# A change to a kernel

A Trainium2 kernel in raw Bass. Each change is traced through the code before it is run; then its result is given, and at the end why.

## The inputs

From the reference program:

~~~python
kernel_name = 'mk_prb_d2_jaxref_r8_5f08c1'
~~~

The reference program's inputs, by name, type and shape:

~~~text
L0_attn_x: float32 [1, 2048, 256]
L0_attn_Wqk: float32 [256, 256]
L0_attn_bqk: float32 [256]
L0_attn_Wv: float32 [256, 256]
L0_attn_bv: float32 [256]
L0_attn_Wu: float32 [256, 256]
L0_attn_bu: float32 [256]
L0_attn_Wo: float32 [256, 256]
L0_attn_bo: float32 [256]
L0_attn_ln_g: float32 [256]
L0_attn_ln_b: float32 [256]
L0_ffn_router_weight: float32 [8, 256]
L0_ffn_sh_gate: float32 [1024, 256]
L0_ffn_sh_up: float32 [1024, 256]
L0_ffn_sh_down: float32 [256, 1024]
L0_ffn_r_gate: float32 [128, 256]
L0_ffn_r_up: float32 [128, 256]
L0_ffn_r_down: float32 [256, 128]
L1_attn_W_q: float32 [256, 256]
L1_attn_W_dkv: float32 [64, 256]
L1_attn_W_uk: float32 [256, 64]
L1_attn_W_uv: float32 [256, 64]
L1_attn_W_o_w: float32 [256, 256]
L1_attn_W_o_b: float32 [256]
L1_ffn_gate_w: float32 [704, 256]
L1_ffn_up_w: float32 [704, 256]
L1_ffn_down_w: float32 [256, 704]
L1_ffn_gate_s: float32 [704]
L1_ffn_up_s: float32 [704]
L1_ffn_down_s: float32 [256]
~~~

## The kernel

This version passes the check below. Parts that the changes do not touch are left out, as marked.

~~~python
from contextlib import ExitStack
import concourse.bass as bass
from concourse import mybir
F32 = mybir.dt.float32
F32R = mybir.dt.float32r
BF16 = mybir.dt.bfloat16
ALU = mybir.AluOpType
ACT = mybir.ActivationFunctionType
AX_X = mybir.AxisListType.X
P = 128
T = 2048
D = 256
HEADS = 16
DH = D // HEADS
BLK = 512
NB = T // BLK
TPB = BLK // P
KD = D // P
INTER = 1024
MS = INTER // P
M0 = MS + 1
NR = 8
LAT = 64
M1 = 6
EPS = 1e-5
PAIRS = HEADS // 2
STACK = 3 * DH
QK_SCALE = 1.0 / DH ** 0.5
HI, LO = 0, 1
PASSES = ((HI, HI), (HI, LO), (LO, HI))
NEG = -1e30
LEAD, LAG = 6, 2
RAW1 = KD * 512 + KD * 264 + KD * D + 2 * KD * M0 * P + M0 * D
RAW2 = KD * D + KD * 2 * LAT + 2 * D + 2 * KD * M1 * P + M1 * D + KD * D
def tally(plan, signals):
    count, table = {}, {}
    for step in plan:
        for name, n in signals[step[0]]:
            count[name] = count.get(name, 0) + n
            table[name, step] = count[name]
    return table
def stage1_plan():
    plan = [("ln", 0), ("w", 0), ("w", 1), ("T", 0, 0), ("T", 0, 1), ("wp", 2), ("w", 3), ("w", 4), ("w", 5), ("xb", 0)]
    for b in range(NB):
        for i in range(TPB):
            plan.append(("proj", TPB * b + i))
            plan += [("ffn", b, 2 * i), ("ffn", b, 2 * i + 1)]
            if i == 1 and b + 1 < NB:
                plan += [("ln", b + 1), ("xb", b + 1)]
        plan += [("ffn", b, MS), ("comb", b)]
        if b + 1 < NB:
            plan.append(("T", b + 1, 0))
        plan.append(("kv", b))
        if b + 1 < NB:
            plan.append(("T", b + 1, 1))
        plan += [("down", TPB * b + i) for i in range(TPB)]
    return plan
SIGNALS1 = {
    "w": [("w_hi", 1), ("w_lo", 1)],
    "wp": [("w_hi", 1), ("wp_lo", 1)],
    "ln": [("stats", TPB), ("aggr", TPB), ("vareps", 1), ("rstd", 1), ("ln_done", TPB)],
    "xb": [("xb_done", 1)],
    "T": [("T_done", 1), ("T_hi", 1), ("T_lo", 1)],
    "proj": [("proj_done", 1), ("z_done", 2), ("top_done", 1), ("zrelu", 1), ("act_z", 2), ("q_done", 1), ("zt", 1), ("quv", 2)],
    "ffn": [("gu_done", 1), ("tanh_done", 1), ("w_done", 1), ("h_raw", 1), ("h_hi", 1), ("h_lo", 1)],
    "kv": [("kv_done", 1)],
    "comb": [("gap", 1), ("egap", 1), ("comb_step", 3)],
    "down": [("down_done", 1), ("routed", 1), ("res_done", 1)],
}
def stage2_plan():
    def a(b):
        return [[("qT", b, 0)], [("qT", b, 1)], [("out", b, 0)], [("out", b, 1)], [("oT", b, 0)], [("oT", b, 1)],
                [("wo", b, 0)], [("wo", b, 1), ("ln2", b), ("xb2", b)], [], [("xT", b, 0), ("xT", b, 1)]]
    plan = [("w2", 0), ("kvx",)] + [s for piece in a(0)[:2] for s in piece]
    rest = [("w2d",), ("w2", 1), ("w2", 2), ("w2", 3), ("w2", 4), ("w2p", 5), ("w2", 6), ("w2p", 7)]
    for piece in a(0)[2:]:
        plan += piece + rest[:1]
        rest = rest[1:]
    plan += rest
    for b in range(NB):
        own = [[("q", b, 0), ("q", b, 1), ("st", b, 0)], [("c", b)], [("f1", b, 0)], [("k", b, 0), ("k", b, 1), ("st", b, 1)],
               [("v", b, 0), ("v", b, 1)], [("f1", b, 1)], [("f1", b, 2)], [("f1", b, 3)], [("f1", b, 4)], [("f1", b, 5)],
               [("d1", b, 0), ("d1", b, 1)]]
        other = a(b + 1) if b + 1 < NB else []
        for k, piece in enumerate(own):
            plan += piece
            if k < len(other):
                plan += other[k]
    return plan
SIGNALS2 = {
    "w2": [("w2_hi", 1), ("w2_lo", 1)],
    "w2p": [("w2_hi", 1), ("w2p_lo", 1)],
    "w2d": [("scaled", 3)],
    "kvx": [("kv_raw", 1), ("kv_hi", 1), ("kv_lo", 1)],
    "qT": [("T2_done", 1), ("T2_hi", 1), ("T2_lo", 1)],
    "oT": [("T2_done", 1), ("T2_hi", 1), ("T2_lo", 1)],
    "xT": [("T2_done", 1), ("T2_hi", 1), ("T2_lo", 1)],
    "out": [("nat_done", 1), ("o_stats", 2), ("o_aggr", 2), ("o_eps", 1), ("o_rstd", 1), ("o_norm", 1),
            ("o_gate", 3), ("nat_free", 1)],
    "wo": [("nat_done", 1), ("nat_free", 1)],
    "ln2": [("stats2", TPB), ("aggr2", TPB), ("vareps2", 1), ("rstd2", 1), ("ln2_done", TPB)],
    "xb2": [("xb2_done", 1)],
    "q": [("col_done", 1), ("col_hi", 1), ("col_lo", 1)],
    "k": [("col_done", 1), ("col_hi", 1), ("col_lo", 1)],
    "c": [("col_done", 1), ("col_hi", 1), ("col_lo", 1)],
    "v": [("nat_done", 1), ("nat_free", 1)],
    "f1": [("gu2_done", 1), ("tanh2_done", 1), ("w2_done", 1), ("h2_raw", 1), ("h2_hi", 1), ("h2_lo", 1)],
    "st": [("staged", 16 * 6)],
    "d1": [("nat_done", 1), ("nat_free", 1)],
}
def stage3_plan():
    steps = [(j, p) for j in range(NB) for p in range(PAIRS)]
    maxima, ends, turn = [], [], []
    for s in steps:
        maxima.append(("ld", *s))
        for n, unit in enumerate((i, c) for i in range(TPB) for c in range(s[0] + 1)):
            maxima.append(("mx", *s, *unit))
            if n == 1:
                maxima += turn
        turn = [("mt", *s)]
        maxima.append(("mr", *s))
        ends.append(len(maxima) + 4)
    maxima += turn
    plan, done, products, extras = [], 0, [], []
    for n, s in enumerate(steps):
        count = TPB * (s[0] + 1)
        for kt in range(count):
            after = ends[n + 1] - ends[n] if n + 1 < len(steps) else 0
            goal = min(len(maxima), ends[n] + LEAD + kt * after // count)
            plan += maxima[done:goal]
            done = max(done, goal)
            plan.append(("sxd" if kt >= TPB * s[0] else "sx", *s, kt))
            products.append(("pv", *s, kt))
            if len(products) > LAG:
                step = products.pop(0)
                plan.append(step)
                if step[3] == TPB * (step[1] + 1) - 1:
                    plan.append(("cx", *step[1:3]))
                    extras.append(("ct", *step[1:3]))
                    if step[2] == PAIRS - 1:
                        extras += [(kind, step[1], i) for i in range(TPB) for kind in ("fa", "fb")]
                elif extras:
                    plan.append(extras.pop(0))
    plan += products + extras
    plan += [("cx", *steps[-1]), ("ct", *steps[-1])] + [(k, NB - 1, i) for i in range(TPB) for k in ("fa", "fb")]
    return plan
SIGNALS3 = {
    "ld": [],
    "mx": [("mx_done", 2), ("mx_red", 2)],
    "mr": [("m_all", 1)],
    "mt": [("m_turned", 1), ("m_neg", 1)],
    "sx": [("s_done", 1), ("p_exp", 1)],
    "sxd": [("s_done", 1), ("p_exp", 1), ("p_masked", 1)],
    "pv": [("pv_done", 1)],
    "cx": [("cx_out", 1)],
    "ct": [("cx_turned", 1), ("cx_rden", 1), ("cx_norm", 2)],
    "fa": [("fin_turned", 1), ("fin_hi", 1), ("fin_lo", 1)],
    "fb": [("fin_done", 1), ("fin_sum", 1)],
}
def build(nc, A, out):
    plan1, plan2, plan3 = stage1_plan(), stage2_plan(), stage3_plan()
    at1, at2, at3 = tally(plan1, SIGNALS1), tally(plan2, SIGNALS2), tally(plan3, SIGNALS3)
    def before(plan, step, kinds, n=1):
        where = plan.index(step)
        for s in reversed(plan[:where]):
            if s[0] in kinds:
                n -= 1
                if n == 0:
                    return s
        return None
    ctx = ExitStack()
    with ctx:
        def sb(name, shape, dt=F32, scope=ctx):
            return scope.enter_context(nc.sbuf_tensor(name, shape, dt))
# ... lines 175 to 197 left out
        bo0 = sb("bo0", [P, D], F32, s1)
        xT1 = sb("xT1", [P, 2, KD, BLK], F32R, s1)
        xn1 = sb("xn1", [P, TPB, D], F32, s1)
        z = sb("z", [P, 2, 776], F32, s1)
# ... lines 202 to 204 left out
        vn = sb("vn", [P, 2, TPB, D], F32, s1)
        tg1 = sb("tg1", [P, 2, BLK], F32, s1)
        hr1 = sb("hr1", [P, 2, BLK], F32, s1)
        raw1 = sb("raw1", [P, RAW1], F32, raw_scope)
        raw_scope.close()
        hT1 = sb("hT1", [P, 2, M0, BLK], F32R, s1)
        top = sb("top", [P, T // P, 8], F32, s1)
        gate = sb("gate", [P, 4, T // P], F32, s1)
# ... lines 213 to 217 left out
        wq1 = sb("wq1", [P, 2, KD, D], F32R, s2)
        wc1 = sb("wc1", [P, 2, KD, 2 * LAT], F32R, s2)
        wk1 = sb("wk1", [LAT, 2, D], F32R, s2)
        wv1 = sb("wv1", [LAT, 2, D], F32R, s2)
        wg1 = sb("wg1", [P, 2, KD, M1 * P], F32R, s2)
        wu1 = sb("wu1", [P, 2, KD, M1 * P], F32R, s2)
        wd1 = sb("wd1", [P, 2, M1, D], F32R, s2)
        ones_row = sb("ones_row", [HEADS, 2, P], F32, s2)
        gs1 = sb("gs1", [P, M1], F32, s2)
        us1 = sb("us1", [P, M1], F32, s2)
        gus1 = sb("gus1", [P, M1], F32, s2)
        ds1 = sb("ds1", [P, D], F32, s2)
        bo1 = sb("bo1", [P, D], F32, s2)
        qT2 = sb("qT2", [P, 2, KD, BLK], F32R, s2)
        xT2 = sb("xT2", [P, 2, KD, BLK], F32R, s2)
        on = sb("on", [P, TPB, D], F32, s2)
        cT = sb("cT", [P, 2, BLK], F32R, s2)
        tg2 = sb("tg2", [P, 2, BLK], F32, s2)
        hr2 = sb("hr2", [P, 2, BLK], F32, s2)
        raw2 = sb("raw2", [P, RAW2], F32, raw2_scope)
        raw2_scope.close()
        qks = sb("qks", [P, 2, 2, BLK], F32R, s2)
        hT2 = sb("hT2", [P, 2, M1, BLK], F32R, s2)
        s2.close()
        NSTK = 3
        ks = sb("ks", [P, NSTK, T], F32R, s23)
        qs = sb("qs", [P, NSTK, 2, BLK], F32R, s23)
        pr = sb("pr", [P, 4, 2, BLK], F32, s23)
        cmask = sb("cmask", [P, BLK], F32, s23)
        junk = sb("junk", [P, 2, BLK], BF16, s23)
        mxp = sb("mxp", [P, 2, 2 * TPB, NB], F32, s23)
        mall = sb("mall", [P, 2, 2 * TPB], F32, s23)
        mT = sb("mT", [2 * TPB, 2, P], F32R, s23)
        cxT = sb("cxT", [P, 2, 2 * P], F32, s23)
        rden = sb("rden", [P, 2, 2, 4], F32, s23)
        cx = sb("cx", [P, 2, TPB, D], F32, s23)
        fT = sb("fT", [P, 2, KD, P], F32R, s23)
        yo = sb("yo", [P, 2, D], F32, s23)
        s23.close()
        s12.close()
        bank = [ctx.enter_context(nc.psum_tensor(f"bank{i}", [P, 512], F32)) for i in range(4)]
        pairA = ctx.enter_context(nc.psum_tensor("pairA", [P, 2, 512], F32))
        pairB = ctx.enter_context(nc.psum_tensor("pairB", [P, 2, 512], F32))
        gu = [pairA, pairB]
        scr_q = nc.dram_tensor("scr_q", [HEADS, STACK + 1, T], F32, kind="Internal").ap()
        scr_k = nc.dram_tensor("scr_k", [HEADS, STACK + 1, T], F32, kind="Internal").ap()
        names = {n for sig in (SIGNALS1, SIGNALS2, SIGNALS3) for v in sig.values() for n, _ in v}
        names |= {"x_first", "x_rest", "z_bias_in", "qv_in", "gate_up_in", "down_in", "const_in", "mhalf_set",
                  "raw2_in", "vec2_in", "ones_set", "ones_stored", "vv_set", "cmask_in", "ln_halved", "ident_in", "slot_zero"}
        names |= {f"stack_in{i}" for i in range(NSTK)} | {f"{n}{i}" for n in ("m_row", "fin_stored") for i in range(2)}
        S = {n: ctx.enter_context(nc.semaphore(n)) for n in sorted(names)}
        def wait1(eng, name, step):
            eng.wait_ge(S[name], at1[name, step])
        def wait2(eng, name, step):
            eng.wait_ge(S[name], at2[name, step])
        def wait3(eng, name, step):
            eng.wait_ge(S[name], at3[name, step])
        def wait_stacks(eng, j, p):
            s = j * PAIRS + p
            eng.wait_ge(S[f"stack_in{s % NSTK}"], 64 * (s // NSTK + 1))
        def wait_row(eng, s):
            eng.wait_ge(S[f"m_row{s % 2}"], 32 * (s // 2 + 1))
        def last(plan, kinds):
            return before(plan + [("end",)], ("end",), kinds)
        def stage1_over(eng):
            for name, kinds in (("down_done", "down"), ("kv_done", "kv"), ("res_done", "down"), ("h_hi", "ffn"),
                                ("h_lo", "ffn"), ("act_z", "proj"), ("quv", "proj"), ("q_done", "proj"), ("egap", "comb")):
                wait1(eng, name, last(plan1, (kinds,)))
        def stage2_over(eng):
            for name, kinds in (("nat_done", "d1"), ("nat_free", "d1"), ("col_lo", "k"), ("T2_hi", "xT"), ("T2_lo", "xT"),
                                ("h2_hi", "f1"), ("h2_lo", "f1"), ("o_gate", "out"), ("staged", "st")):
                wait2(eng, name, last(plan2, (kinds,)))
        def product(pe, out, lhsT, rhs, n, start=True, stop=True):
            steps = [(k, a, b) for k in range(n) for a, b in PASSES]
            for i, (k, a, b) in enumerate(steps):
                mm = pe.matmul(out, lhsT(a, k), rhs(b, k), start=start and i == 0, stop=stop and i == len(steps) - 1)
            return mm
        def tiles(i, w=P):
            return slice(i * w, (i + 1) * w)
        def landing(raw, shapes):
            at, views = 0, []
            for k, n in shapes:
                views.append(raw[:, at:at + k * n].rearrange("p (k n) -> p k n", k=k))
                at += k * n
            return views
# ... lines 303 to 310 left out
        def halves2(i):
            if i in (2, 3):
                return raw2v[i][0:LAT, 0, :], split2[i][:, HI, :], split2[i][:, LO, :]
            return raw2v[i], split2[i][:, HI], split2[i][:, LO]
        bank_kv, bank_T, bank_n = bank[0], bank[1], bank[2:4]
        block = ctx.enter_context(nc.Block())
        @block.sync
        def _(sp):
# ... lines 319 to 355 left out
            sp.wait_ge(S["ones_stored"], 2 * 16 * (T // P))
            sp.dma_start(cmask[:], A["causal"]).then_inc(S["cmask_in"], 16)
            out_v = out.rearrange("(n p) d -> p n d", p=P)
            for step in plan3:
                if step[0] == "ld":
# ... lines 361 to 364 left out
                    else:
                        jj, pp = divmod(s - NSTK, PAIRS)
                        wait3(sp, "s_done", ("sxd", jj, pp, TPB * (jj + 1) - 1))
                    for e in range(2):
                        sp.dma_start(ks[64 * e:64 * e + STACK + 1, s % NSTK, 0:(j + 1) * BLK].bitcast(F32),
                                     scr_k[2 * p + e, :, 0:(j + 1) * BLK]).then_inc(S[f"stack_in{s % NSTK}"], 16)
                        sp.dma_start(qs[64 * e:64 * e + STACK + 1, s % NSTK, e, :].bitcast(F32),
                                     scr_q[2 * p + e, :, tiles(j, BLK)]).then_inc(S[f"stack_in{s % NSTK}"], 16)
                elif step[0] == "mt":
                    _, j, p = step
# ... lines 375 to 386 left out
        def _(pe):
            def turn(psum, src, i):
                return pe.transpose(psum, src, ident[:])
            pe.wait_ge(S["ident_in"], 16)
            for step in plan1:
                kind = step[0]
                if kind == "T":
                    _, b, k = step
                    wait1(pe, "ln_done", ("ln", b))
                    prev = before(plan1, step, ("T",))
                    if prev:
# ... lines 398 to 401 left out
                elif kind == "proj":
# ... lines 403 to 407 left out
                    if n:
                        wait1(pe, "z_done", ("proj", n - 1))
                    if b:
                        wait1(pe, "res_done", ("down", TPB * b - 1))
                    lhs = lambda a, k: xT1[:, a, k, tiles(i)]
                    product(pe, bank_n[0][:], lhs, lambda a, k: wqv[:, a, k, :], KD)
                    product(pe, bank_n[1][:, 0:264], lhs, lambda a, k: wur[:, a, k, :], KD).then_inc(S["proj_done"], 1)
                elif kind == "ffn":
                    _, b, m = step
                    f = b * M0 + m
                    if f == 0:
                        wait1(pe, "wp_lo", ("wp", 2))
                        wait1(pe, "w_lo", ("w", 3))
                    if f >= 2:
                        wait1(pe, "h_raw", ("ffn", *divmod(f - 2, M0)))
                    rhs = lambda a, k: xT1[:, a, k, :]
                    product(pe, gu[f % 2][:, 0, :], lambda a, k: wg[:, a, k, tiles(m)], rhs, KD)
                    product(pe, gu[f % 2][:, 1, :], lambda a, k: wup[:, a, k, tiles(m)], rhs, KD).then_inc(S["gu_done"], 1)
                elif kind == "kv":
                    b = step[1]
                    for i in range(TPB):
                        n = TPB * b + i
                        wait1(pe, "quv", ("proj", n))
                        wait1(pe, "q_done", ("proj", n))
                        for hf in range(2):
                            mm = pe.matmul(bank_kv[:, tiles(hf)], qn[:, n, tiles(hf)], vn[:, b % 2, i, tiles(hf)],
                                           start=(n == 0 and hf == 0), stop=(n == T // P - 1), skip_group_check=True)
                    mm.then_inc(S["kv_done"], 1)
                elif kind == "down":
                    n = step[1]
                    b, i = divmod(n, TPB)
                    wait1(pe, "h_lo", ("ffn", b, MS))
                    wait1(pe, "z_done", ("proj", TPB * b + TPB - 1))
                    if n == 0:
                        wait1(pe, "w_lo", ("w", 4))
# ... lines 443 to 449 left out
            for step in plan2:
# ... lines 451 to 464 left out
                elif kind in ("out", "wo", "v", "d1"):
# ... lines 466 to 482 left out
                    for t in range(2):
# ... lines 484 to 491 left out
                        elif kind == "v":
                            mm = product(pe, o[:, tiles(t, D)], lambda a, k: cT[0:LAT, a, tiles(i)],
                                         lambda a, k: wv1[:, a, :], 1)
                        else:
                            mm = product(pe, o[:, tiles(t, D)], lambda a, m: hT2[:, a, m, tiles(i)],
                                         lambda a, m: wd1[:, a, m, :], M1)
                    mm.then_inc(S["nat_done"], 1)
                elif kind in ("q", "c", "k"):
                    b = step[1]
                    prev = before(plan2, step, ("q", "c", "k"))
                    if prev:
                        wait2(pe, "col_lo", prev)
                    else:
                        wait2(pe, "kv_raw", ("kvx",))
                    rhs = lambda a, k: xT2[:, a, k, :]
# ... lines 507 to 510 left out
                    elif kind == "c":
                        wait2(pe, "w2_lo", ("w2", 1))
                        mm = product(pe, bank[0][:], lambda a, k: wc1[:, a, k, :], rhs, KD)
                    else:
                        wait2(pe, "col_lo", ("c", b))
                        wait2(pe, "w2_lo", ("w2", 2))
                        mm = product(pe, bank[0][:], lambda a, k: wk1[:, a, tiles(step[2])],
                                     lambda a, k: cT[0:LAT, a, :], 1)
                    mm.then_inc(S["col_done"], 1)
                elif kind == "f1":
                    _, b, m = step
                    f = b * M1 + m
                    if f == 0:
                        wait2(pe, "w2_lo", ("w2", 4))
                        wait2(pe, "w2p_lo", ("w2p", 5))
                    if f >= 2:
                        wait2(pe, "h2_raw", ("f1", *divmod(f - 2, M1)))
                    rhs = lambda a, k: xT2[:, a, k, :]
                    product(pe, gu[f % 2][:, 0, :], lambda a, k: wg1[:, a, k, tiles(m)], rhs, KD)
                    product(pe, gu[f % 2][:, 1, :], lambda a, k: wu1[:, a, k, tiles(m)], rhs, KD)\
                        .then_inc(S["gu2_done"], 1)
            stage2_over(pe)
            wait2(pe, "w2p_lo", ("w2p", 7))
            def misc_free(step):
                prev = before(plan3, step, ("mt", "ct", "fa", "fb"))
                if prev:
                    wait3(pe, {"mt": "m_neg", "ct": "cx_norm", "fa": "fin_lo", "fb": "fin_sum"}[prev[0]], prev)
            units = scores = 0
            for step in plan3:
                kind = step[0]
                if kind == "mx":
                    _, j, p, i, c = step
                    slot = (j * PAIRS + p) % NSTK
                    wait_stacks(pe, j, p)
                    w = BLK if c < j else (i + 1) * P
                    for e in range(2):
                        if units:
                            pe.wait_ge(S["mx_red"], 2 * units - 1 + e)
                        pe.matmul(bank_n[e][:, 0:w], qs[:, slot, e, tiles(i)], ks[:, slot, c * BLK:c * BLK + w],
                                  start=True, stop=True).then_inc(S["mx_done"], 1)
                    units += 1
                elif kind == "mt":
                    _, j, p = step
                    wait3(pe, "m_all", ("mr", j, p))
                    misc_free(step)
                    pe.transpose(bank[1][0:2 * TPB, 0:P], mall[:, (j * PAIRS + p) % 2, :], ident[:])\
                        .then_inc(S["m_turned"], 1)
                elif kind in ("sx", "sxd"):
                    _, j, p, kt = step
                    slot = (j * PAIRS + p) % NSTK
                    off = max(0, kt - TPB * j) * P
                    wait_row(pe, j * PAIRS + p)
                    if scores >= 2:
                        pe.wait_ge(S["p_exp"], scores - 1)
                    for e in range(2):
                        mm = pe.matmul(gu[scores % 2][:, e, off:], ks[:, slot, tiles(kt)], qs[:, slot, e, off:],
                                       start=True, stop=True)
                    mm.then_inc(S["s_done"], 1)
                    scores += 1
                elif kind == "pv":
                    _, j, p, kt = step
                    own = ("sxd" if kt >= TPB * j else "sx", j, p, kt)
                    g = at3["s_done", own] - 1
                    off = max(0, kt - TPB * j) * P
                    wait3(pe, "p_masked" if own[0] == "sxd" else "p_exp", own)
                    if kt == 0 and (j or p):
                        wait3(pe, "cx_out", before(plan3, step, ("cx",)))
                    todo = [(e, hf) for hf in range(2) for e in range(2) if off < (hf + 1) * 2 * P]
                    for e, hf in todo:
                        lo = max(off, hf * 2 * P)
                        c = 2 * e + hf
                        mm = pe.matmul(bank[0][32 * c:32 * c + 32, lo - hf * 2 * P:2 * P], vv[:, kt, 2 * p + e, :],
                                       pr[:, g % 4, e, lo:(hf + 1) * 2 * P], start=(kt == 0),
                                       stop=(kt == TPB * j + 2 * hf + 1))
                    mm.then_inc(S["pv_done"], 1)
                elif kind == "ct":
# ... lines 587 to 592 left out
                elif kind == "fa":
                    _, j, i = step
                    wait3(pe, "cx_norm", ("ct", j, PAIRS - 1))
                    misc_free(step)
                    for k in range(KD):
                        mm = pe.transpose(bank[1][:, tiles(k)], cx[:, j % 2, i, tiles(k)], ident[:])
                    mm.then_inc(S["fin_turned"], 1)
                elif kind == "fb":
                    _, j, i = step
                    wait3(pe, "fin_lo", ("fa", j, i))
                    misc_free(step)
                    product(pe, bank[1][:, 0:D], lambda a, k: fT[:, a, k, :], lambda a, k: wo1[:, a, k, :], KD)\
                        .then_inc(S["fin_done"], 1)
        @block.scalar
        def _(act):
            for step in plan1:
                kind = step[0]
                if kind in ("w", "wp"):
                    i = step[1]
                    act.wait_ge(S[arrived1[i][0]], arrived1[i][1])
                    act.activation(split1[i][:, HI], raw1v[i], ACT.Copy, scale=scale1[i]).then_inc(S["w_hi"], 1)
                elif kind == "T":
                    _, b, k = step
                    wait1(act, "T_done", step)
                    act.activation(xT1[:, HI, k, :], bank_T[:], ACT.Copy).then_inc(S["T_hi"], 1)
                elif kind == "proj":
                    n = step[1]
                    wait1(act, "z_done", step)
                    if n >= 2:
                        wait1(act, "quv", ("proj", n - 2))
                        wait1(act, "q_done", ("proj", n - 2))
                    act.activation(ez[:, n % 2, :], z[:, n % 2, 0:D], ACT.Exp).then_inc(S["act_z"], 1)
                    act.activation(tz[:, n % 2, :], z[:, n % 2, D:3 * D], ACT.Tanh, scale=0.5).then_inc(S["act_z"], 1)
                elif kind == "ffn":
                    _, b, m = step
                    f = b * M0 + m
                    wait1(act, "gu_done", step)
                    if f >= 2:
                        wait1(act, "h_raw", ("ffn", *divmod(f - 2, M0)))
                    act.activation(tg1[:, f % 2, :], gu[f % 2][:, 0, :], ACT.Tanh, scale=0.5).then_inc(S["tanh_done"], 1)
                    wait1(act, "h_raw", step)
                    if f == 0:
                        wait1(act, "w_lo", ("w", 5))
                        wait1(act, "wp_lo", ("wp", 2))
                    if b:
                        wait1(act, "down_done", ("down", TPB * b - 1))
                    act.activation(hT1[:, HI, m, :], hr1[:, f % 2, :], ACT.Copy).then_inc(S["h_hi"], 1)
                elif kind == "comb":
                    b = step[1]
                    wait1(act, "gap", step)
# ... lines 643 to 645 left out
            for step in plan2:
# ... lines 647 to 655 left out
                elif kind in ("qT", "oT", "xT"):
                    _, b, k = step
                    wait2(act, "T2_done", step)
                    to = xT2 if kind == "xT" else qT2
                    act.activation(to[:, HI, k, :], bank_T[:], ACT.Copy).then_inc(S["T2_hi"], 1)
                elif kind in ("q", "k"):
                    _, b, hf = step
# ... lines 663 to 688 left out
            for step in plan3:
# ... lines 690 to 707 left out
                elif kind == "cx":
# ... lines 709 to 711 left out
                    if s >= 2:
                        wait3(act, "cx_turned", ("ct", *divmod(s - 2, PAIRS)))
                    act.activation(cxT[:, p % 2, :], bank[0][:, 0:2 * P], ACT.Copy).then_inc(S["cx_out"], 1)
                elif kind == "fa":
# ... lines 716 to 723 left out
        def _(dve):
            def normalise(which, source, to, count, sems, waits):
                stats, aggr, eps, rs, done = sems
                for i in range(count):
# ... lines 728 to 735 left out
                for i in range(count):
                    dve.tensor_scalar(to(i), source(i), mvar[:, which, i, 0:1], rstd[:, which, i:i + 1],
                                      ALU.subtract, ALU.mult).then_inc(S[done[i]], 1)
            def low(out, raw, hi, sem, scale=1.0):
                if scale == 1.0:
                    dve.tensor_tensor(out, raw, hi, ALU.subtract).then_inc(S[sem], 1)
                else:
                    dve.scalar_tensor_tensor(out, raw, scale, hi, ALU.mult, ALU.subtract).then_inc(S[sem], 1)
            for step in plan1:
                kind = step[0]
                if kind == "ln":
# ... lines 747 to 749 left out
                    else:
                        dve.wait_ge(S["x_rest"], 32)
                        wait1(dve, "T_done", ("T", b - 1, 1))
                        wait1(dve, "ln_done", ("ln", b - 1))
                    normalise(0, lambda i: x[:, TPB * b + i, :], lambda i: xn1[:, i, :], TPB,
                              ("stats", "aggr", "vareps", "rstd", ["ln_done"] * TPB),
# ... lines 756 to 764 left out
                elif kind == "proj":
# ... lines 766 to 769 left out
                    if n >= 2:
                        wait1(dve, "quv", ("proj", n - 2))
                        wait1(dve, "q_done", ("proj", n - 2))
                    dve.tensor_tensor(z[:, n % 2, 0:512], bank_n[0][:], bias_z[:, 0:512], ALU.add).then_inc(S["z_done"], 1)
                    dve.tensor_tensor(z[:, n % 2, 512:776], bank_n[1][:, 0:264], bias_z[:, 512:776], ALU.add)\
                        .then_inc(S["z_done"], 1)
                    wait1(dve, "z_done", step)
                    dve.tensor_scalar(zr[:, n % 2, :], z[:, n % 2, 0:D], 0.0, -1.0, ALU.max, ALU.add)\
                        .then_inc(S["zrelu"], 1)
                    dve.max(top[:, n, :], z[:, n % 2, 768:776]).then_inc(S["top_done"], 1)
                    wait1(dve, "act_z", step)
                    wait1(dve, "zrelu", step)
                    dve.scalar_tensor_tensor(qn[:, n, :], ez[:, n % 2, :], 1.0, zr[:, n % 2, :], ALU.min, ALU.add)\
                        .then_inc(S["q_done"], 1)
                elif kind == "ffn":
# ... lines 785 to 787 left out
                    dve.scalar_tensor_tensor(tg1[:, f % 2, :], tg1[:, f % 2, :], 1.0, gu[f % 2][:, 0, :],
                                             ALU.add, ALU.mult).then_inc(S["w_done"], 1)
                    if f >= 2:
                        wait1(dve, "h_lo", ("ffn", *divmod(f - 2, M0)))
                    wait1(dve, "w_done", step)
                    dve.tensor_tensor(hr1[:, f % 2, :], gu[f % 2][:, 1, :], tg1[:, f % 2, :], ALU.mult)\
                        .then_inc(S["h_raw"], 1)
                elif kind == "comb":
                    b = step[1]
                    sl = tiles(b, TPB)
                    wait1(dve, "top_done", ("proj", TPB * b + TPB - 1))
                    dve.tensor_tensor(gate[:, 0, sl], top[:, sl, 1], top[:, sl, 0], ALU.subtract).then_inc(S["gap"], 1)
                    wait1(dve, "egap", step)
                    c0 = at1["comb_step", step] - 3
                    dve.tensor_scalar(gate[:, 2, sl], gate[:, 1, sl], 1.0, None, ALU.add).then_inc(S["comb_step"], 1)
                    dve.wait_ge(S["comb_step"], c0 + 1)
                    dve.reciprocal(gate[:, 2, sl], gate[:, 2, sl]).then_inc(S["comb_step"], 1)
# ... lines 805 to 807 left out
                elif kind == "down":
                    n = step[1]
                    b = n // TPB
                    wait1(dve, "down_done", step)
                    wait1(dve, "comb_step", ("comb", b))
                    wait1(dve, "xb_done", ("xb", b))
                    o = bank_n[n % 2]
                    dve.scalar_tensor_tensor(x[:, n, :], o[:, D:], gate[:, 3, n:n + 1], x[:, n, :], ALU.mult, ALU.add)\
                        .then_inc(S["routed"], 1)
                    wait1(dve, "routed", step)
                    dve.tensor_tensor(x[:, n, :], o[:, 0:D], x[:, n, :], ALU.add).then_inc(S["res_done"], 1)
            stage1_over(dve)
            dve.wait_ge(S["raw2_in"], 16 * 8)
            dve.wait_ge(S["const_in"], 16 * 3)
            for step in plan2:
# ... lines 823 to 835 left out
                elif kind == "kvx":
                    for_both = bdmask[:].unsqueeze(1).broadcast_to([P, 2, P])
                    kv = bank_kv[:, 0:D].rearrange("p (h e) -> p h e", h=2)
                    dve.tensor_tensor(kvr[:], kv, for_both, ALU.mult).then_inc(S["kv_raw"], 1)
                    wait2(dve, "kv_hi", step)
                    wait2(dve, "kv_raw", step)
# ... lines 842 to 861 left out
                elif kind == "wo" or kind == "d1":
# ... lines 863 to 866 left out
                    if kind == "d1":
                        wait2(dve, "xb2_done", ("xb2", b))
                    dve.tensor_tensor(x[:, n:n + 2, :], o[:].rearrange("p (t d) -> p t d", t=2), x[:, n:n + 2, :], ALU.add)\
                        .then_inc(S["nat_free"], 1)
                elif kind == "ln2":
# ... lines 872 to 886 left out
                elif kind == "v":
                    _, b, pair = step
                    o = bank_n[(at2["nat_done", step] - 1) % 2]
                    n = TPB * b + 2 * pair
                    wait2(dve, "nat_done", step)
                    dve.wait_ge(S["vv_set"], 2)
                    dve.tensor_copy(vv[:, n:n + 2, :, 0:DH], o[:].rearrange("p (t h d) -> p t h d", t=2, h=HEADS))\
                        .then_inc(S["nat_free"], 1)
                elif kind == "f1":
                    _, b, m = step
                    f = b * M1 + m
                    wait2(dve, "tanh2_done", step)
                    dve.scalar_tensor_tensor(tg2[:, f % 2, :], tg2[:, f % 2, :], 1.0, gu[f % 2][:, 0, :],
                                             ALU.add, ALU.mult).then_inc(S["w2_done"], 1)
                    if f >= 2:
                        wait2(dve, "h2_lo", ("f1", *divmod(f - 2, M1)))
                    wait2(dve, "w2_done", step)
                    dve.scalar_tensor_tensor(hr2[:, f % 2, :], gu[f % 2][:, 1, :], gus1[:, m:m + 1], tg2[:, f % 2, :],
                                             ALU.mult, ALU.mult).then_inc(S["h2_raw"], 1)
            stage2_over(dve)
            dve.wait_ge(S["cmask_in"], 16)
            units = 0
            for step in plan3:
                kind = step[0]
                if kind == "mx":
                    _, j, p, i, c = step
                    for e in range(2):
                        dve.wait_ge(S["mx_done"], 2 * units + e + 1)
                        to = mxp[:, (j * PAIRS + p) % 2, TPB * e + i, c:c + 1]
                        if c < j:
                            dve.tensor_reduce(to, bank_n[e][:], AX_X, ALU.max).then_inc(S["mx_red"], 1)
                        else:
                            w = (i + 1) * P
                            if units:
                                dve.wait_ge(S["mx_red"], 2 * units + e - 1)
                            dve.tensor_tensor_reduce(junk[:, e, 0:w], bank_n[e][:, 0:w], cmask[:, BLK - w:], 1.0, 0.0,
                                                     ALU.add, ALU.max, to).then_inc(S["mx_red"], 1)
                    units += 1
                elif kind == "mr":
                    _, j, p = step
                    s = j * PAIRS + p
                    dve.wait_ge(S["mx_red"], 2 * units)
                    if s >= 2:
                        wait3(dve, "m_turned", ("mt", *divmod(s - 2, PAIRS)))
                    dve.tensor_reduce(mall[:, s % 2, :], mxp[:, s % 2, :, 0:j + 1], AX_X, ALU.max).then_inc(S["m_all"], 1)
                elif kind == "ct":
                    _, j, p = step
                    wait3(dve, "cx_turned", step)
                    turned = bank[1][:, 0:2 * P].rearrange("p (t e h w) -> p t e h w", t=2, e=2, h=2)
                    den = bank[1][:, 0:2 * P].rearrange("p (t c w) -> p t c w", t=2, c=4)[:, :, :, DH]
                    prev = before(plan3, step, ("ct",))
                    if prev:
                        wait3(dve, "cx_norm", prev)
                    if j >= 2:
                        wait3(dve, "fin_turned", ("fa", j - 2, TPB - 1))
                    dve.reciprocal(rden[:, p % 2, :, :], den).then_inc(S["cx_rden"], 1)
                    wait3(dve, "cx_rden", step)
                    for t in range(2):
                        to = cx[:, j % 2].rearrange("p (h t) (g d) -> p t g h d", t=2, d=DH)[:, t, 2 * p:2 * p + 2]
                        scale = rden[:, p % 2, t, :].rearrange("p (e h) -> p e h", e=2).unsqueeze(3)\
                            .broadcast_to([P, 2, 2, DH])
                        dve.tensor_tensor(to, turned[:, t, :, :, 0:DH], scale, ALU.mult).then_inc(S["cx_norm"], 1)
                elif kind == "fa":
                    wait3(dve, "fin_hi", step)
                    low(fT[:, LO], bank[1][:, 0:D].rearrange("p (k t) -> p k t", k=KD), fT[:, HI], "fin_lo")
                elif kind == "fb":
# ... lines 953 to 955 left out
                    if n >= 2:
                        dve.wait_ge(S[f"fin_stored{i % 2}"], 16 * (n // 2))
                    dve.tensor_tensor(yo[:, i % 2, :], bank[1][:, 0:D], x[:, n, :], ALU.add).then_inc(S["fin_sum"], 1)
        @block.gpsimd
        def _(pool):
            pool.memset(mhalf[:], -0.5).then_inc(S["mhalf_set"], 1)
            pool.wait_ge(S["mhalf_set"], 1)
            def power(which, count, sem_in, value, sem_out):
                pool.wait_ge(S[sem_in], value)
                pool.tensor_tensor(rstd[:, which, 0:count], veps[:, which, 0:count], mhalf[:, 0:count], ALU.pow)\
                    .then_inc(S[sem_out], 1)
            for step in plan1:
                kind = step[0]
                if kind == "ln":
                    if step[1]:
                        wait1(pool, "ln_done", ("ln", step[1] - 1))
                    power(0, TPB, "vareps", at1["vareps", step], "rstd")
                elif kind == "xb":
                    b = step[1]
                    wait1(pool, "ln_done", ("ln", b))
                    pool.wait_ge(S["x_rest"], 32)
                    sl = tiles(b, TPB)
# ... lines 978 to 984 left out
                elif kind == "proj":
                    n = step[1]
                    b, i = divmod(n, TPB)
                    if b >= 2:
                        wait1(pool, "kv_done", ("kv", b - 2))
                    wait1(pool, "act_z", step)
                    pool.tensor_tensor(tz[:, n % 2, :], tz[:, n % 2, :], z[:, n % 2, D:3 * D], ALU.mult)\
# ... lines 992 to 1053 left out
            for slot in range(NSTK):
                pool.memset(ks[:, slot, :].bitcast(F32), 0.0).then_inc(S["slot_zero"], 1)
                pool.memset(qs[:, slot].bitcast(F32), 0.0).then_inc(S["slot_zero"], 1)
            for step in plan3:
                if step[0] == "sxd":
# ... lines 1059 to 1065 left out
def kernel(**inputs):
# ... lines 1067 to 1070 left out
    def padded(w, axis):
        pad = [(0, 0)] * w.ndim
        pad[axis] = (0, M1 * P - w.shape[axis])
        return np.pad(w, pad)
# ... lines 1075 to 1107 left out
    for name, value in laid.items():
        value = np.ascontiguousarray(value)
        arrays[f"in_{name}"] = value
        aps[name] = nc.dram_tensor(f"in_{name}", value.shape, mybir.dt.from_np(value.dtype), kind="ExternalInput").ap()
    out = nc.dram_tensor("out_y", (T, D), F32, kind="ExternalOutput").ap()
# ... lines 1113 to 1116 left out
~~~

## The check

Each version is built for the chip and then run in the instruction-level simulator with its race detector on. The run must end, and the outputs must be finite and agree with the reference within bounds. A version can fail by a data race, a semaphore race, a deadlock, NaN or inf, wrong values, a read of memory that it has not written, or a refusal by the build. The simulator fills memory that was never written with NaN and refuses most reads of bytes that still belong to an earlier tile.

## Change 1, to the kernel above

~~~diff
--- before.py
+++ after.py
@@ -29,7 +29,7 @@
 HI, LO = 0, 1
 PASSES = ((HI, HI), (HI, LO), (LO, HI))
 NEG = -1e30
-LEAD, LAG = 6, 2
+LEAD, LAG = 12, 2
 RAW1 = KD * 512 + KD * 264 + KD * D + 2 * KD * M0 * P + M0 * D
 RAW2 = KD * D + KD * 2 * LAT + 2 * D + 2 * KD * M1 * P + M1 * D + KD * D
 def tally(plan, signals):
@@ -40,17 +40,18 @@
             table[name, step] = count[name]
     return table
 def stage1_plan():
-    plan = [("ln", 0), ("w", 0), ("w", 1), ("T", 0, 0), ("T", 0, 1), ("wp", 2), ("w", 3), ("w", 4), ("w", 5), ("xb", 0)]
+    plan = [("ln", 0), ("w", 0), ("w", 1), ("T", 0, 0), ("T", 0, 1), ("wp", 2), ("proj", 0), ("w", 3), ("proj", 1),
+            ("proj", 2), ("w", 4), ("proj", 3), ("w", 5), ("xb", 0)]
     for b in range(NB):
         for i in range(TPB):
-            plan.append(("proj", TPB * b + i))
+            if b:
+                plan.append(("proj", TPB * b + i))
             plan += [("ffn", b, 2 * i), ("ffn", b, 2 * i + 1)]
             if i == 1 and b + 1 < NB:
                 plan += [("ln", b + 1), ("xb", b + 1)]
-        plan += [("ffn", b, MS), ("comb", b)]
         if b + 1 < NB:
             plan.append(("T", b + 1, 0))
-        plan.append(("kv", b))
+        plan += [("ffn", b, MS), ("comb", b), ("kv", b)]
         if b + 1 < NB:
             plan.append(("T", b + 1, 1))
         plan += [("down", TPB * b + i) for i in range(TPB)]
@@ -113,13 +114,13 @@
     maxima, ends, turn = [], [], []
     for s in steps:
         maxima.append(("ld", *s))
-        for n, unit in enumerate((i, c) for i in range(TPB) for c in range(s[0] + 1)):
+        for n, unit in enumerate((i, c, e) for i in range(TPB) for c in range(s[0] + 1) for e in range(2)):
             maxima.append(("mx", *s, *unit))
-            if n == 1:
+            if n == 3:
                 maxima += turn
         turn = [("mt", *s)]
         maxima.append(("mr", *s))
-        ends.append(len(maxima) + 4)
+        ends.append(len(maxima) + 6)
     maxima += turn
     plan, done, products, extras = [], 0, [], []
     for n, s in enumerate(steps):
@@ -127,9 +128,11 @@
         for kt in range(count):
             after = ends[n + 1] - ends[n] if n + 1 < len(steps) else 0
             goal = min(len(maxima), ends[n] + LEAD + kt * after // count)
-            plan += maxima[done:goal]
+            half = done + max(0, goal - done) // 2
+            plan += maxima[done:half]
+            plan.append(("sxd" if kt >= TPB * s[0] else "sx", *s, kt))
+            plan += maxima[half:goal]
             done = max(done, goal)
-            plan.append(("sxd" if kt >= TPB * s[0] else "sx", *s, kt))
             products.append(("pv", *s, kt))
             if len(products) > LAG:
                 step = products.pop(0)
@@ -146,7 +149,7 @@
     return plan
 SIGNALS3 = {
     "ld": [],
-    "mx": [("mx_done", 2), ("mx_red", 2)],
+    "mx": [("mx_done", 1), ("mx_red", 1)],
     "mr": [("m_all", 1)],
     "mt": [("m_turned", 1), ("m_neg", 1)],
     "sx": [("s_done", 1), ("p_exp", 1)],
@@ -539,15 +542,14 @@
             for step in plan3:
                 kind = step[0]
                 if kind == "mx":
-                    _, j, p, i, c = step
+                    _, j, p, i, c, e = step
                     slot = (j * PAIRS + p) % NSTK
                     wait_stacks(pe, j, p)
                     w = BLK if c < j else (i + 1) * P
-                    for e in range(2):
-                        if units:
-                            pe.wait_ge(S["mx_red"], 2 * units - 1 + e)
-                        pe.matmul(bank_n[e][:, 0:w], qs[:, slot, e, tiles(i)], ks[:, slot, c * BLK:c * BLK + w],
-                                  start=True, stop=True).then_inc(S["mx_done"], 1)
+                    if units >= 2:
+                        pe.wait_ge(S["mx_red"], units - 1)
+                    pe.matmul(bank_n[units % 2][:, 0:w], qs[:, slot, e, tiles(i)], ks[:, slot, c * BLK:c * BLK + w],
+                              start=True, stop=True).then_inc(S["mx_done"], 1)
                     units += 1
                 elif kind == "mt":
                     _, j, p = step
@@ -614,6 +616,8 @@
                 elif kind == "T":
                     _, b, k = step
                     wait1(act, "T_done", step)
+                    if b:
+                        wait1(act, "gu_done", ("ffn", b - 1, MS))
                     act.activation(xT1[:, HI, k, :], bank_T[:], ACT.Copy).then_inc(S["T_hi"], 1)
                 elif kind == "proj":
                     n = step[1]
@@ -909,23 +913,23 @@
             for step in plan3:
                 kind = step[0]
                 if kind == "mx":
-                    _, j, p, i, c = step
-                    for e in range(2):
-                        dve.wait_ge(S["mx_done"], 2 * units + e + 1)
-                        to = mxp[:, (j * PAIRS + p) % 2, TPB * e + i, c:c + 1]
-                        if c < j:
-                            dve.tensor_reduce(to, bank_n[e][:], AX_X, ALU.max).then_inc(S["mx_red"], 1)
-                        else:
-                            w = (i + 1) * P
-                            if units:
-                                dve.wait_ge(S["mx_red"], 2 * units + e - 1)
-                            dve.tensor_tensor_reduce(junk[:, e, 0:w], bank_n[e][:, 0:w], cmask[:, BLK - w:], 1.0, 0.0,
-                                                     ALU.add, ALU.max, to).then_inc(S["mx_red"], 1)
+                    _, j, p, i, c, e = step
+                    scores = bank_n[units % 2]
+                    dve.wait_ge(S["mx_done"], units + 1)
+                    to = mxp[:, (j * PAIRS + p) % 2, TPB * e + i, c:c + 1]
+                    if c < j:
+                        dve.tensor_reduce(to, scores[:], AX_X, ALU.max).then_inc(S["mx_red"], 1)
+                    else:
+                        w = (i + 1) * P
+                        if units >= 2:
+                            dve.wait_ge(S["mx_red"], units - 1)
+                        dve.tensor_tensor_reduce(junk[:, units % 2, 0:w], scores[:, 0:w], cmask[:, BLK - w:], 1.0, 0.0,
+                                                 ALU.add, ALU.max, to).then_inc(S["mx_red"], 1)
                     units += 1
                 elif kind == "mr":
                     _, j, p = step
                     s = j * PAIRS + p
-                    dve.wait_ge(S["mx_red"], 2 * units)
+                    dve.wait_ge(S["mx_red"], units)
                     if s >= 2:
                         wait3(dve, "m_turned", ("mt", *divmod(s - 2, PAIRS)))
                     dve.tensor_reduce(mall[:, s % 2, :], mxp[:, s % 2, :, 0:j + 1], AX_X, ALU.max).then_inc(S["m_all"], 1)
~~~

### Trace

1. The hunks, in order.
 - `LEAD` goes from 6 to 12. It sets how far the maxima list runs ahead in `stage3_plan`.
 - `stage1_plan`: proj 0..3 move in among `w` 3..5, ahead of `("xb", 0)`, and `("T", b+1, 0)` moves before `("ffn", b, MS)`. This touches `xT1`, `bank_T`, `bank_n`, `z`, `T_*`, `gu_done` and `proj_done`.
 - `stage3_plan` maxima: `mx` steps gain index `e`, the turn is inserted at `n == 3`, and `ends` adds 6.
 - `stage3_plan` merge: the maxima batch is halved around the `sx`/`sxd` step.
 - `SIGNALS3["mx"]`: one `mx_done` and one `mx_red` per step.
 - PE `mx`: bank `bank_n[units % 2]`, wait `mx_red >= units - 1`.
 - ACT `T`: new wait on `gu_done` of `("ffn", b-1, MS)`.
 - DVE `mx` and `mr`: same renumbering, on `junk`, `mxp` and `mx_red`.

2. Early projections. Could the `w` 3..5 waits now form a cycle with proj?
 - PE proj n waits `z_done` of n-1, which DVE gives in plan order.
 - ACT proj n waits `z_done`, and from n = 2 also `quv` and `q_done` of n-2.
 - Every engine walks the same plan, and each printed wait names the same or an earlier step.
 - `z`, `ez`, `zr` and `tz` have two slots, and the reuse waits name `("proj", n - 2)`. For n = 2 that is proj 0, already earlier in the plan.
 - The n == 0 waits of PE and DVE are in lines left out. `w` 0, `w` 1 and `T` 0 still precede proj 0.

3. Does any memory change hands earlier? `hT1` is allocated after `raw_scope.close()`.
 - `raw1` holds 1024 + 528 + 512 + 4608 + 2304 = 8976 floats, 35904 bytes per partition.
 - `hT1` holds 2*9*512 = 9216 floats, 36864 bytes, so if allocation stacks upward it covers all of `raw1` and `top` starts beyond it.
 - The first `hT1` write at f == 0 waits `w_lo` of `("w", 5)` and `wp_lo` of `("wp", 2)`. Proj does not write `hT1`. Closed.

4. `("T", b+1, 0)` before `("ffn", b, 8)`: does it overwrite block b of the single-buffered `xT1` while ffn m = 8 reads it?
 - PE only writes `bank_T` there. The HI half is written by ACT, after the added `wait1(act, "gu_done", ("ffn", b - 1, MS))`.
 - The Trainium skill's TensorE page says matmuls start and complete in program order, so this also covers the proj reads.
 - DVE's LO write takes HI as an input. Its wait is in lines left out, and the printed structure has it following `T_hi`.
 - For a cycle: with b = 0, ACT at T(1,0) needs `gu_done` of ffn(0,8). PE needs `h_raw` of ffn(0,6) for that. ACT and DVE both passed ffn(0,6) and ffn(0,7) earlier in plan order. PE issues T(1,0) on `ln_done` of block 1, which is also earlier. No cycle.

5. `comb` and `kv` keep their place after ffn(b,8) and before the `down` steps. `comb_step`, `gap` and `egap` are retallied by `tally`. Nothing changes for them.

6. `mx` renumbering.
 - PE unit 0 uses `bank_n[0]` and unit 1 `bank_n[1]`, both free after `stage2_over`.
 - Unit 2 reuses bank 0 and waits `mx_red >= 1`, the reduction of unit 0. Unit u waits u-1, which is the reduction of unit u-2.
 - DVE waits `mx_done >= units + 1`, the matching matmul. `junk[:, units % 2]` is reused after `mx_red >= units - 1`, again unit u-2.
 - `mr` waits `mx_red >= units`, with `units` already incremented, so all partial maxima are complete. The destination `TPB * e + i` is unchanged. Closed.

7. The merged plan must place `("mt", s)` before the first score step of s, because PE `sx`/`sxd` begins with `wait_row(pe, j * PAIRS + p)`. The maxima list for the first two steps, both j = 0, is as follows.
 - Step 0: index 0 is `ld`. There are TPB * 1 * 2 = 8 `mx` at 1..8. `turn` is empty at n == 3. `mr` is at 9. The length is 10, so `ends[0]` = 16.
 - Step 1: `ld` at 10, `mx` at 11, 12, 13, 14, then at n == 3 `maxima += turn` puts `("mt", 0, 0)` at 15. The other four `mx` are at 16..19 and `mr` at 20. The length is 21, so `ends[1]` = 27.

8. Merge loop, n = 0, kt = 0.
 - `done` = 0 and `goal = ends[0] + LEAD` = 16 + 12 = 28.
 - `half = done + max(0, goal - done) // 2` = 14.
 - `plan += maxima[0:14]` takes indices 0..13, ending in the third `mx` of step 1.
 - Then comes `("sxd", 0, 0, 0)`, since kt = 0 >= TPB * 0.
 - Only afterwards does `plan += maxima[14:28]` bring index 15, `("mt", 0, 0)`. The old loop placed all of `maxima[done:goal]` first.

9. Does PE really stall on that order?
 - At `("sxd", 0, 0, 0)` PE executes `wait_row(pe, 0)`, that is `eng.wait_ge(S["m_row0"], 32)`.
 - The transpose `pe.transpose(bank[1][0:2 * TPB, 0:P], mall...)` with `.then_inc(S["m_turned"], 1)` is PE's own later `mt` step. PE cannot reach it past the wait.
 - The row must come from `mT`, which needs the transposed maxima. The SP branch `elif step[0] == "mt":` is partly left out and is the apparent source of the `m_row` increments. No printed line raises `m_row0` earlier.
 - SP can issue the row DMA only once `mT` holds data, so after `m_turned` and `m_neg`. PE waits for `m_row0`, the row waits for `m_turned`, and `m_turned` waits for PE.

10. Could other steps escape or repeat this? For n = 1, `done` is the last goal of n = 0: 16 + 12 + 3 * 11 // 4 = 36. `("mt", 0, 1)` is at `ends[1] - 1` = 26, already emitted. From the second step on the lead covers the halving, so the fault sits only at the first score step, which every run must pass.

11. Could another fault come first? Stages 1 and 2 show no open access in the printed lines, and the `mx` units before the first `sxd` are correctly guarded. No new tensor, shape or operand form is added that the build would refuse. The circular wait depends on plan order alone, so it holds on every schedule. The forecast is a deadlock at PE's first `sxd`, on `m_row0 >= 32`. The main reservation is the SP lines left out.

Verdict before the run: it deadlocks (chance of passing: 3 in 100).

### Result

The version deadlocked.

~~~text
DeadlockException: Deadlock detected!
simulate(): machine quiescent with 27 timeline(s) still parked — deadlock:
  core 0 I-11022: parked on SemWait { wait: SyncWait { sync_type: semaphore, id: 153, ant_name: Some("mx_done"), wait_mode: sem_ge_imm, wait_value: Some(12), wait_reg: None }, receive_overhead_ns: 11 }
  core 0 I-13281: parked on SemWait { wait: SyncWait { sync_type: semaphore, id: 165, ant_name: Some("p_exp"), wait_mode: sem_ge_imm, wait_value: Some(1), wait_reg: None }, receive_overhead_ns: 35 }
  core 0 I-198: parked on SemWait { wait: SyncWait { sync_type: semaphore, id: 148, ant_name: Some("m_neg"), wait_mode: sem_ge_imm, wait_value: Some(1), wait_reg: None }, receive_overhead_ns: 0 }
[cut]
~~~

## Trying a fix

Steps 7 to 9 found it: eleven `mx` steps precede the first `sxd`, so `mx_done` misses 12; `m_neg` and `p_exp` miss 1. The repair needs `mt` first. The same halving puts `mx` of s = 3 before `("sxd", 0, 0, 3)`, which frees its slot.

~~~diff
--- before.py
+++ after.py
@@ -129,5 +129,5 @@
             after = ends[n + 1] - ends[n] if n + 1 < len(steps) else 0
             goal = min(len(maxima), ends[n] + LEAD + kt * after // count)
-            half = done + max(0, goal - done) // 2
+            half = goal if kt == 0 else done if kt == count - 1 else done + max(0, goal - done) // 2
             plan += maxima[done:half]
             plan.append(("sxd" if kt >= TPB * s[0] else "sx", *s, kt))
~~~

At kt = 0 the whole batch, with index 15, now precedes the score. At n = 0, kt = 2 ends at 16 + 12 + 5 = 33, so `ld` of s = 3 at 32 is out; halving kt = 3 would put its `mx`, 33, before the score that `ld` awaits. The last score now goes first. Later j = 0 steps repeat these offsets; larger j leaves more room. The remaining risk is a race in left-out lines, hidden by the deadlock. Chance of passing: 86 in 100.

The patched version passed the check.

The run confirms that the patched version passes, in the simulator only and not on a chip. The second cycle was never run alone. The patch cures the fault, but gives up the split at the first and last scores of all steps. From n = 1 the turn is already emitted, so the kt = 0 branch adds order there. "Later j = 0 steps repeat these offsets" fails at n = 6, where `ld` of s = 9 is at 106 and the last goal is 102, and at n = 7, where `after` is 19. From n = 6 the last-score branch adds order too.

## Why change 1 failed

The deciding rule is in the code: queues follow the plan and `wait_ge` blocks, so an engine cannot wait for what its own later step feeds. Before the change the whole batch preceded each score, and the last goal of n = 0 was 21, just past the `ld` at 20 and short of the first `mx` of step 3. The Trainium skill lists unsatisfiable waits as a cause of hangs, so a chip would hang too.

The trace in hindsight. The forecast was right, by the real cause. Steps 7 to 9 decided it.

Step 10 is false: "the fault sits only at the first score step". At kt = 3 of n = 0, index 33, the first `mx` of step 3, precedes the `sxd` that frees slot 0, a second cycle that the patched version lacks. Its 36 and 26 are correct.

Step 2 is false in "each printed wait names the same or an earlier step": the added ACT wait at `("T", b, 0)` names `("ffn", b - 1, MS)`, which the new plan puts later, and the SP wait at `ld` of s = 3 names `("sxd", 0, 0, 3)`, also later. Step 4 examined the first of these; the second is part of the cycle that step 10 missed.

Step 4's LO write and step 9's link through SP rested on left-out lines. The result supports the link; the patched version's pass supports the early `T` order within the simulator.

To carry over. When a merged plan is split or its lead raised, index the batches by hand, at the first and the last score of a step and where the step length changes. Check that each step stands after the same engine's step that feeds its wait, and that no step needs the refill of a ring slot whose last reader is a later step of the same engine.
